# A change to a kernel

A Trainium2 kernel in raw Bass. Each change is traced through the code before it is run; then its result is given, and at the end why.

## The kernel

This version passes the check below. Parts that the changes do not touch are left out, as marked.

~~~python
from contextlib import ExitStack
import concourse.bass as bass
from concourse import mybir
ALU = mybir.AluOpType
ACT = mybir.ActivationFunctionType
AX = mybir.AxisListType.X
F32 = mybir.dt.float32
BF16 = mybir.dt.bfloat16
I32 = mybir.dt.int32
P = 128
NODES = 125
BIG = float(2.0 ** 100)
# ... lines 13 to 15 left out
KT = 4
GE = KT * P
def ds(start, n):
    return bass.ds(start, n)
def loop(eng, lo, hi, step=1):
    return eng.bass.Fori(lo, hi, step, engines=(eng.engine,), hint_back_edge=True)
def wait(eng, sem, value):
    if isinstance(value, int) and value <= 0:
        return
    eng.wait_ge(sem, value)
def wait_tick(eng, tick, sem, value):
    if isinstance(value, int) and value <= 0:
        return
    eng.wait_ge(sem, value)
    eng.sem_inc(tick, 1)
class Chain:
    def __init__(self, eng, sem, tick=None):
        self.eng, self.sem, self.tick, self.base, self.n = eng, sem, tick, 0, 0
    def __call__(self, ins):
        self.n += 1
        ins.then_inc(self.sem, 1)
        self.eng.wait_ge(self.sem, self.base + self.n)
    def mark(self, ins):
        self.n += 1
        ins.then_inc(self.sem, 1)
    def sync(self):
        self.eng.wait_ge(self.sem, self.base + self.n)
    def loop(self, hi, step, per, body):
        assert hi % step == 0
        before = self.base + self.n
        with loop(self.eng, 0, hi - step + 1, step) as i0:
            self.base, self.n = i0 * per + before, 0
            body(i0, step)
# ... lines 49 to 64 stand in the diff
        for u in range(count):
            body(i0 + u, u, flags(u), (lambda d, u=u: v[BLOCK_BACK + u - d]))
    steps(0, UNROLL, lambda u: tuple(u >= lag for lag in LAGS))
    before = link.base + link.n if link else 0
    with loop(eng, UNROLL, n - UNROLL + 1, UNROLL) as i0:
        if link:
            link.base, link.n = (i0 - UNROLL) * PER_GROUP + before, 0
        steps(i0, UNROLL, lambda u: (True,) * 4)
        assert not link or link.n == PER_GROUP * UNROLL, link.n
# ... lines 74 to 80 stand in the diff
    R = relT.shape[1]
    NB = N // NODES
    assert NB * NODES == N and NODES <= P and NB % 10 == 0 and NB <= 64
    PS = 125
    ES = E // PS
    CUTS = [0, ES * 2 // 25, ES * 6 // 25, ES * 11 // 25, ES * 18 // 25, ES]
    HIDDEN = ES * 23 // 25
    assert PS * ES == E and all(c % 32 == 0 for c in CUTS + [HIDDEN])
    NG0 = -(-(E + NB * (GE - 1)) // GE)
    NG = -(-NG0 // 8) * 8
    T1 = NG * KT
    MIN_ROUNDS = -(-(-(-E // GE)) // UNROLL)
    NGD = -(-(-(-E // GE)) // 8) * 8
# ... lines 94 to 103 stand in the diff
    PC = KC // 4
    RING = 4
    K_HIST = 2 * (RC // 3)
    HISTS = (TD - 8) // (2 * RC - K_HIST) // 8 * 8
    AB = 2 * NB + 2
    with ExitStack() as ctx:
        def sb(name, shape, dt=F32):
            return ctx.enter_context(nc.sbuf_tensor(name, shape, dt))
        def sem(name):
            return ctx.enter_context(nc.semaphore(name))
# ... lines 114 to 123 stand in the diff
        p12 = sb("p12", [P, 2 * R])
        group_block = sb("group_block", [P, BLOCK_LEAD + NG], I32)
        n_extra = sb("n_extra", [P, 1], I32)
        window0 = sb("window0", [P, NGD], I32)
        n_sweeps = sb("n_sweeps", [P, 1], I32)
        rel_dst = sb("rel_dst", [P, NGD, KT])
# ... lines 130 to 133 left out
        rec_e = sb("rec_e", [P, T1, 4], I32)
# ... lines 135 to 138 left out
        tick = sem("tick")
        staged = [sem(f"staged{h}") for h in range(2)]
        scattered = [sem(f"scattered{h}") for h in range(2)]
        def stage_scatter(sp, b, h):
            wait(sp, scattered[h], b * 256)
            t0 = b * 32 + h * 16
            sp.dma_start(stage_row[:, h, :], row[:, ds(t0, 16)]).then_inc(staged[h], 16)
            sp.dma_start(stage_rec[:, h].rearrange("p t f -> p (t f)"),
                         rec[:, ds(t0, 16), :].rearrange("p t f -> p (t f)")).then_inc(staged[h], 16)
        def scatter(pool, b, h):
            wait_tick(pool, tick, staged[h], b * 32 + 32)
# ... lines 150 to 153 left out
        with ExitStack() as ph:
            def sb1(name, shape, dt=F32):
                return ph.enter_context(nc.sbuf_tensor(name, shape, dt))
            def ps1(name, shape, dt=F32):
                return ph.enter_context(nc.psum_tensor(name, shape, dt))
            def sem1(name):
# ... lines 160 to 166 stand in the diff
            blk_b = sb1("blk_b", [PS, ES], BF16)
            one_b = sb1("one_b", [PS, ES], BF16)
            mask_b = sb1("mask_b", [PS, ES], BF16)
# ... lines 170 to 216 left out
            hot_rdy, hot_used = sem1("hot_rdy"), sem1("hot_used")
# ... lines 218 to 243 left out
            def _(pool):
                pool.iota(iota_i[:], pattern=[[1, 512]], base=0, channel_multiplier=0).then_inc(iota_rdy, 1)
                pool.iota(part_i[:], pattern=[[0, 1]], base=0, channel_multiplier=1).then_inc(iota_rdy, 1)
                pool.memset(grp_dst[:], PAD_DST).then_inc(grp_set, 1)
                pool.memset(grp_src[:], 0).then_inc(grp_set, 1)
                pool.wait_ge(row_rdy, 1)
                pool.wait_ge(rec_rdy, 3)
                pool.wait_ge(blank_st, 16)
                for h in range(2):
                    scatter(pool, 0, h)
                for start, end, c in parts:
                    pool.wait_ge(row_rdy, c + 1)
                    with loop(pool, max(1, start // 32), end // 32) as b:
                        for h in range(2):
                            scatter(pool, b, h)
# ... lines 259 to 358 left out
            def _(dve):
                link = Chain(dve, dv, dtick1)
                def block_of(to, nodes):
                    link(dve.tensor_scalar(to, nodes, 2.0 ** 14 / NODES, 64.0, ALU.mult, ALU.add))
                    link(dve.tensor_scalar(to, to, 14, None, ALU.logical_shift_right))
# ... lines 364 to 371 left out
                link(dve.memset(rec[:, :, 3], 0))
                dve.wait_ge(iota_rdy, 2)
                dve.tensor_copy(iota_b[:], iota_i[:, 0:256])
# ... lines 375 to 380 stand in the diff
                link(dve.tensor_scalar(tri[:], iota_f[:, 0:P], part_f[:], None, ALU.is_gt))
                dve.sem_inc(const_rdy, 1)
                dve.wait_ge(idx_ld, 48)
                block_of(row[:], idx_i[:, 0, :])
                link(dve.tensor_copy(blk_b[:], row[:]))
                dve.sem_inc(blk_rdy, 1)
                dve.scalar_tensor_tensor(out=rec[:, :, 0], in0=row[:], scalar=-float(NODES), in1=idx_i[:, 0, :],
                                         op0=ALU.mult, op1=ALU.add).then_inc(rec_rdy, 1)
# ... lines 389 to 397 left out
                dve.sem_inc(cnt_rdy, 1)
# ... lines 399 to 407 left out
                def place(b0, n):
# ... lines 409 to 411 left out
                    def add():
# ... lines 413 to 477 left out
                def hots(t, j):
                    wait(dve, hot_used, t - 7)
                    dve.tensor_scalar(lo_hot[:, j, :], iota_b[:, 0:P], lo_t[:, ds(t, 1)], None, ALU.is_equal)
                    dve.tensor_scalar(hi_hot[:, j, :], iota_b[:, 0:64], hi_t[:, ds(t, 1)], None, ALU.is_equal
                                      ).then_inc(hot_rdy, 1)
# ... lines 483 to 495 left out
                link(dve.scalar_tensor_tensor(out=rel_dst[:], in0=win_f[:].unsqueeze(2).broadcast_to([P, NGD, KT]),
                                              scalar=-float(NODES), in1=dst_t[:], op0=ALU.mult, op1=ALU.add))
                dve.wait_ge(hot_used, TD)
# ... lines 499 to 505 stand in the diff
        acc = sb("acc", [P, NB, C + 1])
        m_run = sb("m_run", [P, NB])
        inv = sb("inv", [P, NB])
        a_split = sb("a_split", [P, NB, 3, R], BF16)
        cuts4 = [(b, min(b + 4, NB)) for b in range(0, NB, 4)]
        half_cut = cuts4[len(cuts4) // 2][0]
        class Project:
            def __init__(self, ph, tag, src, rhs, k, cols, ready):
                self.src, self.rhs, self.k, self.cols, self.ready = src, rhs, k, cols, ready
                self.turned = ph.enter_context(nc.sbuf_tensor(f"turned_{tag}", [P, 2, 4, P], F32))
                self.ps_e = ph.enter_context(nc.psum_tensor(f"ps_e_{tag}", [P, 2, 4, P], F32))
                self.ps_a = ph.enter_context(nc.psum_tensor(f"ps_a_{tag}", [P, 2, 4, P], F32))
                self.turned_rdy, self.copied, self.made, self.taken = (
                    ph.enter_context(nc.semaphore(f"{n}_{tag}")) for n in ("turned_rdy", "copied", "made", "taken"))
            def tensor(self, pe):
                def product(i, lo, hi):
                    pe.wait_ge(self.copied, i + 1)
                    wait(pe, self.taken, i - 1)
                    for b in range(lo, hi):
                        mm = pe.matmul(self.ps_a[:, i % 2, b - lo, 0:self.cols], lhsT=self.turned[0:self.k, i % 2, b - lo, :],
                                       rhs=self.rhs[0:self.k, 0:self.cols], start=True, stop=True)
                    mm.then_inc(self.made, 1)
                for i, (lo, hi) in enumerate(cuts4):
                    pe.wait_ge(self.ready, 1 if hi <= half_cut else 2)
                    wait(pe, self.copied, i - 1)
                    for b in range(lo, hi):
                        mm = pe.transpose(self.ps_e[0:self.k, i % 2, b - lo, :], self.src[:, b, 0:self.k], ident_f[:])
                    mm.then_inc(self.turned_rdy, 1)
# ... lines 534 to 536 left out
            def scalar(self, act, take=None, then={}):
                for i, (lo, hi) in enumerate(cuts4):
# ... lines 539 to 541 left out
                    wait(act, self.made, i - 1)
                    act.activation(self.turned[0:self.k, i % 2, 0:hi - lo, :], self.ps_e[0:self.k, i % 2, 0:hi - lo, :],
                                   ACT.Copy).then_inc(self.copied, 1)
# ... lines 545 to 550 left out
                eng.wait_ge(self.made, i + 1)
                take(lo, hi, self.ps_a[:, i % 2, 0:hi - lo, 0:self.cols]).then_inc(self.taken, 1)
        class Tables:
# ... lines 554 to 560 stand in the diff
            def scalar(self, act, then={}):
                self.project.scalar(act, lambda lo, hi, ps: act.activation(self.a_all[:, lo:hi, :], ps, ACT.Copy), then)
# ... lines 563 to 577 stand in the diff
                    sp.dma_start(tab_d[self.hop][lo * NODES:hi * NODES].rearrange("(b p) w -> p b w", p=NODES),
                                 tab[0:NODES, lo:hi, :]
                                 ).then_inc(self.tab_st, 16)
                sp.wait_ge(self.tab_st, 32)
        with ExitStack() as ph:
            def sb2(name, shape, dt=F32):
                return ph.enter_context(nc.sbuf_tensor(name, shape, dt))
            def sem2(name):
                return ph.enter_context(nc.semaphore(name))
# ... lines 587 to 595 left out
            ps_p = ph.enter_context(nc.psum_tensor("ps_p", [P, 3, 128], F32))
            rows_rdy = sem2("rows_rdy")
# ... lines 598 to 600 left out
            block = ph.enter_context(nc.Block())
            @block.sync
            def _(sp):
                with loop(sp, HIDDEN // 32, ES // 32) as b:
                    for h in range(2):
                        stage_scatter(sp, b, h)
            @block.gpsimd
            def _(pool):
                with loop(pool, HIDDEN // 32, ES // 32) as b:
                    for h in range(2):
                        scatter(pool, b, h)
                for h in range(2):
                    pool.wait_ge(scattered[h], ES // 32 * 256)
            @block.tensor
            def _(pe):
                pe.wait_ge(fc_ld, 48)
                pe.matmul(ps_p[0:C, 0, 0:R], lhsT=fcw[:, 0:C], rhs=rel[:], start=True, stop=True)
                pe.matmul(ps_p[0:C, 1, 0:R], lhsT=fcw[:, C:2 * C], rhs=rel[:], start=True, stop=True)
                pe.matmul(ps_p[C:C + 1, 2, 0:R], lhsT=fcb[:], rhs=rel[:], start=True, stop=True).then_inc(p_rdy, 1)
                tables.tensor(pe)
# ... lines 621 to 650 left out
            def _(act):
                act.dma_start(fcw[:], fc_w).then_inc(fc_ld, 16)
                act.dma_start(fcb[:], fc_b).then_inc(fc_ld, 16)
                act.dma_start(rel[:], relT).then_inc(fc_ld, 16)
                gv = gate_d.rearrange("(m k) c -> m (k c)", m=2).rearrange("m (t i o) -> m t i o", t=3, o=C)
                for m, b in enumerate((b_ih, b_hh)):
                    for t in range(3):
                        act.dma_start(g_sb[:, m, t, :], gv[m, t]).then_inc(ld2, 16)
                    act.dma_start(b_sb[:, m], b.rearrange("(t i o) -> i t o", t=3, o=C)).then_inc(ld2, 16)
                act.dma_start(h0[:], h_mat).then_inc(ld2, 16)
                act.activation(dis[:], dis[:], ACT.Sqrt).then_inc(sq_rdy, 1)
                act.wait_ge(s_rdy, 1)
                act.activation(rz[:], rz[:], ACT.Sigmoid).then_inc(rz_rdy, 1)
                act.wait_ge(n_rdy, 1)
                act.activation(nn[:], nn[:], ACT.Tanh).then_inc(t_rdy, 1)
# ... lines 666 to 686 stand in the diff
            def wide(v):
                return v[:, lo:hi].unsqueeze(2).broadcast_to([P, hi - lo, C])
            emb, sq = tab[:, lo:hi, 0:C], acc[:, lo:hi, 0:C]
# ... lines 690 to 702 left out
        for hop in range(2):
            with ExitStack() as ph:
                def sbh(name, shape, dt=F32):
                    return ph.enter_context(nc.sbuf_tensor(f"{name}_{hop}", shape, dt))
                def psh(name, shape, dt=F32):
                    return ph.enter_context(nc.psum_tensor(f"{name}_{hop}", shape, dt))
                def semh(name):
                    return ph.enter_context(nc.semaphore(f"{name}_{hop}"))
                if hop:
                    with ExitStack() as st:
                        rows_rdy, dvt = semh("rows_rdy"), semh("dvt")
                        tables = Tables(st, hop, rows_rdy)
                        with nc.Block() as block:
                            @block.tensor
                            def _(pe):
                                tables.tensor(pe)
                            @block.scalar
                            def _(act):
                                norm_root(act, 1, *halves[0])
                                tables.scalar(act, {3: lambda: norm_root(act, 2, *halves[1])})
                            @block.vector
                            def _(dve):
                                link = Chain(dve, dvt)
                                for n, (lo, hi) in enumerate(halves):
                                    finish(dve, link, n + 1, lo, hi)
                                    dve.sem_inc(rows_rdy, 1)
                                dve.memset(acc[:], 0.0)
                                dve.memset(m_run[:], NO_SCORE)
                                tables.vector(dve, link)
                            @block.sync
                            def _(sp):
# ... lines 734 to 765 stand in the diff
                    return eng.value_load(n_extra[0:1, 0:1], min_val=0, max_val=NG // UNROLL - MIN_ROUNDS) + MIN_ROUNDS
                with nc.Block() as block:
                    @block.sync
                    def _(sp):
                        def half(it, h):
# ... lines 771 to 795 stand in the diff
                            g0 = it * 8 + h * 4
                            wait_tick(pool, tick, summed, g0 - 7)
                            wait_tick(pool, tick, staged[h], it * 16 + 16)
                            for g in range(4):
                                if g:
                                    wait_tick(pool, tick, summed, g0 + g - 7)
                                for k in range(KT):
# ... lines 803 to 806 left out
                                    ).then_inc(landed[h * 4 + g], 16)
# ... lines 808 to 813 left out
                    @block.tensor
                    def _(pe):
                        def turn_prob(g, p):
# ... lines 817 to 846 stand in the diff
                                mm = pe.matmul(ps_g[:, p, 0:C + 1], lhsT=prob[:, p, k * P:(k + 1) * P],
                                               rhs=rows[:, u, k, 0:C + 1], start=(k == 0), stop=(k == KT - 1))
# ... lines 849 to 884 stand in the diff
                                wait(act, added, g - 1)
                                act.activation(alpha[:, q:q + 1], m_diff[:, q:q + 1], ACT.Exp).then_inc(exp_rdy, 1)
                        pipelined(act, live(act) * UNROLL, body)
                    @block.vector
                    def _(dve):
# ... lines 890 to 944 stand in the diff
                                                         in1=ps_g[:, q, 0:C + 1], op0=ALU.mult, op1=ALU.add
                                                         ).then_inc(added, 1)
                        n = live(dve) * UNROLL
                        pipelined(dve, n, body, group_block, NB - 1, link)
                        dve.wait_ge(added, n)
                        dve.sem_inc(dtick, 1)
        with ExitStack() as ph:
            def sbl(name, shape, dt=F32):
                return ph.enter_context(nc.sbuf_tensor(name, shape, dt))
            def psl(name, shape, dt=F32):
                return ph.enter_context(nc.psum_tensor(name, shape, dt))
# ... lines 956 to 972 stand in the diff
                def wide(v):
                    return v[:, lo:hi].unsqueeze(2).broadcast_to([P, hi - lo, C])
                link(dve.tensor_reduce(mean[:, lo:hi], x0[:, lo:hi], AX, ALU.add))
# ... lines 976 to 979 left out
                dve.tensor_scalar(var[:, lo:hi], var[:, lo:hi], 1.0 / C, 1e-5, ALU.mult, ALU.add).then_inc(var_rdy, 1)
# ... lines 981 to 986 left out
            with ExitStack() as st:
                x_rdy, parts_rdy, y_st, dvy = map(seml, ("x_rdy", "parts_rdy", "y_st", "dvy"))
                times_w = Project(st, "y", x0, weight, C, C, x_rdy)
                with nc.Block() as block:
                    @block.vector
                    def _(dve):
# ... lines 993 to 1025 left out
                    def _(act):
                        norm_root(act, 3, *halves[0])
                        root(act, 1, *halves[0])
                        times_w.scalar(act, then={2: lambda: norm_root(act, 4, *halves[1]),
                                                  len(cuts4) // 2: lambda: root(act, 2, *halves[1])})
                    @block.tensor
                    def _(pe):
                        times_w.tensor(pe)
                    @block.sync
                    def _(sp):
                        for half, (lo, hi) in enumerate(halves):
                            sp.wait_ge(parts_rdy, half + 1)
                            sp.dma_start(y_d[lo * NODES:hi * NODES].rearrange("(b p) w -> p b w", p=NODES),
                                         y_parts[0:NODES, lo:hi].rearrange("p b j c -> p b (j c)")).then_inc(y_st, 16)
                        sp.wait_ge(y_st, 32)
# ... lines 1041 to 1047 left out
            with nc.Block() as block:
                @block.sync
                def _(sp):
                    sweeps = sp.value_load(n_sweeps[0:1, 0:1], min_val=1, max_val=NB // 2 + 1)
                    with loop(sp, 0, sweeps) as w:
                        with loop(sp, 0, NGD // 8) as it:
                            for h in range(2):
                                sp.wait_ge(summed, w * NGD + it * 8 + (h * 4 - 4 + AHEAD))
                                sp.dma_start(stage_idx[:, h, :], src_cols[:, ds(it * 8 + h * 4, 4), :]
                                             .rearrange("p g k -> p (g k)")).then_inc(staged[h], 16)
                    for n, (lo, hi) in enumerate(halves):
                        sp.wait_ge(fin_rdy, n + 1)
                        sp.dma_start(out[lo * NODES:hi * NODES].rearrange("(b p) c -> p b c", p=NODES),
                                     x0[0:NODES, lo:hi, :]).then_inc(out_st, 16)
                    sp.wait_ge(out_st, 32)
                @block.gpsimd
                def _(pool):
                    sweeps = pool.value_load(n_sweeps[0:1, 0:1], min_val=1, max_val=NB // 2 + 1)
                    with loop(pool, 0, sweeps) as w:
                        with loop(pool, 0, NGD // 8) as it:
                            for h in range(2):
                                f0 = w * NGD + it * 8 + h * 4
                                wait_tick(pool, tick, summed, f0 - 3 + AHEAD)
                                wait_tick(pool, tick, staged[h], (w * (NGD // 8) + it) * 16 + 16)
                                for g in range(4):
                                    if g:
                                        wait_tick(pool, tick, summed, f0 + g - 3 + AHEAD)
                                    for k in range(KT):
# ... lines 1076 to 1079 left out
                                        ).then_inc(landed[g], 16)
                @block.tensor
                def _(pe):
                    pe.sem_inc(summed, AHEAD)
                    sweeps = pe.value_load(n_sweeps[0:1, 0:1], min_val=1, max_val=NB // 2 + 1)
                    with loop(pe, 0, sweeps) as w:
                        with loop(pe, 0, NGD - 3, 4) as i0:
                            for u in range(4):
                                f = w * NGD + i0 + u
                                pe.wait_ge(landed[u], (w * NGD + i0) * 16 + 64)
                                pe.wait_ge(near_rdy, f + 1)
                                pe.wait_ge(added, f - 1 + AHEAD)
# ... lines 1092 to 1099 stand in the diff
                @block.vector
                def _(dve):
                    link = Chain(dve, dvl)
                    dve.sem_inc(added, AHEAD)
                    sweeps = dve.value_load(n_sweeps[0:1, 0:1], min_val=1, max_val=NB // 2 + 1)
# ... lines 1105 to 1111 stand in the diff
                        first = dve.value_load(window0[0:1, ds(i, 1)], min_val=0, max_val=NB - 1)
                        t = total[0:NODES, ds(first + w * 2, 2), :]
                        dve.wait_ge(summed, f + 1 + AHEAD)
                        dve.wait_ge(added, f + AHEAD)
                        dve.tensor_tensor(t, t, ps_g[0:NODES, u % 2, 0:2 * C].rearrange("p (j c) -> p j c", j=2), ALU.add).then_inc(added, 1)
                    with loop(dve, 0, sweeps) as w:
# ... lines 1118 to 1127 left out
                        dve.tensor_scalar(rel_dst[:], rel_dst[:], -2.0 * NODES, None, ALU.add).then_inc(dvl, 1)
                        dve.wait_ge(dvl, w + 1)
                        dve.sem_inc(dtick_l, 1)
# ... lines 1131 to 1140 left out
                def _(act):
                    for n, (lo, hi) in enumerate(halves):
                        root(act, 3 + n, lo, hi)
# ... lines 1144 to 1166 left out
~~~

## The check

Each version is built for the chip and then run in the instruction-level simulator with its race detector on. The run must end, and the outputs must be finite and agree with the reference within bounds. A version can fail by a data race, a semaphore race, a deadlock, NaN or inf, wrong values, a read of memory that it has not written, or a refusal by the build. The simulator fills memory that was never written with NaN and refuses most reads of bytes that still belong to an earlier tile. The race detector takes semaphore waits and drains, with what follows from them, as order. Queue order serves between TensorE's matmuls and transposes, except in the row-tile case below; on another engine it does not order a compute instruction's write after an earlier compute instruction's read, whatever the distance. It also counts as data races, when nothing orders them, two engines on one PSUM bank and 32-partition quadrant, reads included; two matmuls from different row tiles of one tiling mode into one bank and quadrant; and two Pool instructions in which different Q7 cores both read or both write the same 16 partitions, the cores being counted from each operand's start partition. A wait on an engine's compute instruction covers its earlier compute instructions. Most reads of SBUF or PSUM bytes last written under another tensor's name are refused, padding included.

## Change 1, to the kernel above

~~~diff
--- before.py
+++ after.py
@@ -49,16 +49,17 @@
             self.eng.sem_inc(self.tick, 1)
             assert self.n == per * step, (self.n, per)
         self.base, self.n = before + hi * per, 0
-BLOCK_BACK = 4
+BLOCK_BACK = 6
 def blocks_from(eng, table, i0, n, top):
     _, v = eng.bass.values_load_multi_w_load_instructions(
         table[0:1, ds(i0 + BLOCK_LEAD - BLOCK_BACK, n + BLOCK_BACK)], engines=(eng.engine,), min_val=0, max_val=top,
         skip_runtime_bounds_check_because="the table is held below the number of blocks")
     return v
 BLOCK_LEAD = 8
-LAGS = (0, 1, 3, 4)
+LAGS = (0, 1, 4, 5)
 LAG = LAGS[-1]
 UNROLL = 8
+LO_AHEAD = 5
 def pipelined(eng, n, body, table=None, top=0, link=None):
     def steps(i0, count, flags):
         v = blocks_from(eng, table, i0, UNROLL if count == UNROLL else 0, top) if table is not None else None
@@ -74,7 +75,7 @@
     if link:
         link.base, link.n = (n - UNROLL) * PER_GROUP + before, 0
     steps(n, LAG, lambda u: tuple(u < lag for lag in LAGS))
-PER_GROUP = 7
+PER_GROUP = 8
 def gnn_kernel(nc, x, src, dst, typ, relT, fc_w, fc_b, w_ih, w_hh, h_col, h_mat, b_ih, b_hh, out):
     N, C = x.shape
     E = src.shape[0]
@@ -94,10 +95,8 @@
     GP = NGD // 4
     GLAST = E // GE
     TD = NGD * KT
+    W = 128
     ONE, SC = C, C + 1
-    W = SC + 3 * R // 2
-    SB = 2 * SC
-    assert 3 * R % 2 == 0
     FLAT = C * C
     KC = FLAT // P
     RC = 3 * FLAT // 512
@@ -114,10 +113,13 @@
         rec_d = nc.dram_tensor("rec_d", (P * T1, 4), I32).ap()
         tab_d = [nc.dram_tensor(f"tab{h}_d", (N, W), F32).ap() for h in range(2)]
         y_d = nc.dram_tensor("y_d", (N, 3 * C), BF16).ap()
-        s_d = [nc.dram_tensor(f"s{h}_d", (4, GE), F32).ap() for h in range(2)]
+        s_d = [nc.dram_tensor(f"s{h}_d", (8, GE), F32).ap() for h in range(2)]
+        lo_d = nc.dram_tensor("lo_d", (NG, GE), BF16).ap()
         gate_d = nc.dram_tensor("gate_d", (2 * RC, 512), F32).ap()
         iota_f = sb("iota_f", [P, 512])
         iota_b = sb("iota_b", [P, 256], BF16)
+        part_f = sb("part_f", [P, 1])
+        wins = sb("wins", [P, 2, P], BF16)
         ident_f = sb("ident_f", [P, P])
         ident_b = sb("ident_b", [P, P], BF16)
         x0 = sb("x0", [P, NB, C])
@@ -160,7 +162,6 @@
                 return ph.enter_context(nc.semaphore(name))
             iota_i = sb1("iota_i", [P, 512], I32)
             part_i = sb1("part_i", [P, 1], I32)
-            part_f = sb1("part_f", [P, 1])
             tri = sb1("tri", [P, P])
             ones = sb1("ones", [P, P])
             idx_i = sb1("idx_i", [PS, 3, ES], I32)
@@ -375,6 +376,9 @@
                 dve.tensor_copy(iota_f[:], iota_i[:])
                 link(dve.tensor_copy(part_f[:], part_i[:]))
                 link.mark(dve.tensor_scalar(ident_f[:], iota_f[:, 0:P], part_f[:], None, ALU.is_equal))
+                link(dve.memset(wins[:], -2.0 ** 20))
+                for j in range(2):
+                    link.mark(dve.tensor_scalar(wins[:, j, 0:NODES], iota_f[:, 0:NODES], float(j * NODES), None, ALU.add))
                 link.mark(dve.tensor_scalar(ident_b[:], iota_f[:, 0:P], part_f[:], None, ALU.is_equal))
                 link.mark(dve.tensor_scalar(half_off[:], iota_f[:, 0:NB], -1.0, 0.5, ALU.mult, ALU.add))
                 link.mark(dve.memset(sides[:, NB:NB + 1], -float(ES)))
@@ -499,7 +503,6 @@
                 link(dve.tensor_scalar(deg[:], ps_deg[:, 0:NB], 1.0, None, ALU.add))
                 link(dve.tensor_copy(dis[:], deg[:]))
         tab = sb("tab", [P, NB, W])
-        tab_b = tab[:].rearrange("p b w -> p (b w)").bitcast(BF16).rearrange("p (b w) -> p b w", b=NB)
         lo_e = sb("lo_e", [P, T1])
         typ_e = sb("typ_e", [P, T1])
         dst_e = sb("dst_e", [P, T1], I32)
@@ -554,7 +557,7 @@
             def __init__(self, ph, hop, rows_rdy):
                 self.hop = hop
                 self.a_all = ph.enter_context(nc.sbuf_tensor(f"a_all_{hop}", [P, NB, 2 * R], F32))
-                self.project = Project(ph, hop, tab, p12, C + 1, 2 * R, rows_rdy)
+                self.project = Project(ph, hop, tab, p12, P, 2 * R, rows_rdy)
                 self.tab_rdy, self.tab_st = (ph.enter_context(nc.semaphore(f"{n}_{hop}")) for n in ("tab_rdy", "tab_st"))
             def tensor(self, pe):
                 self.project.tensor(pe)
@@ -563,15 +566,12 @@
             def vector(self, dve, link):
                 for half, (lo, hi) in enumerate(((0, half_cut), (half_cut, NB))):
                     dve.wait_ge(self.project.taken, len(cuts4) // 2 if half == 0 else len(cuts4))
-                    tails = [tab_b[:, lo:hi, SB + j * R:SB + (j + 1) * R] for j in range(3)]
-                    heads = [a_split[:, lo:hi, j, :] for j in range(3)]
-                    for a, parts in ((self.a_all[:, lo:hi, R:2 * R], tails), (self.a_all[:, lo:hi, 0:R], heads)):
-                        for j in range(2):
-                            link(dve.tensor_copy(parts[j], a))
-                            link(dve.tensor_tensor(a, a, parts[j], ALU.subtract))
-                        link(dve.tensor_copy(parts[2], a))
-                        if parts is tails:
-                            dve.sem_inc(self.tab_rdy, 1)
+                    a = self.a_all[:, lo:hi, 0:R]
+                    dve.tensor_copy(tab[:, lo:hi, SC:SC + R], self.a_all[:, lo:hi, R:2 * R]).then_inc(self.tab_rdy, 1)
+                    for j in range(3):
+                        link(dve.tensor_copy(a_split[:, lo:hi, j, :], a))
+                        if j < 2:
+                            link(dve.tensor_tensor(a, a, a_split[:, lo:hi, j, :], ALU.subtract))
             def sync(self, sp):
                 for half, (lo, hi) in enumerate(((0, half_cut), (half_cut, NB))):
                     sp.wait_ge(self.tab_rdy, half + 1)
@@ -666,21 +666,39 @@
                 tables.scalar(act)
                 tables.sync(act)
         with ExitStack() as ph:
-            rec_ld = ph.enter_context(nc.semaphore("rec_ld"))
+            rec_ld, lo_rdy, lo_turned, lo_kept, lo_st = (ph.enter_context(nc.semaphore(n)) for n in (
+                "rec_ld", "lo_rdy", "lo_turned", "lo_kept", "lo_st"))
+            CHUNKS = T1 // P
+            assert CHUNKS * P == T1
+            lo_rows = ph.enter_context(nc.sbuf_tensor("lo_rows", [P, CHUNKS, P], BF16))
+            ps_lo = ph.enter_context(nc.psum_tensor("ps_lo", [P, 2, 512], F32))
             block = ph.enter_context(nc.Block())
             @block.sync
             def _(sp):
                 sp.dma_start(rec_e[:].rearrange("p t f -> p (t f)"), rec_d.rearrange("(p t) f -> p (t f)", p=P)
                              ).then_inc(rec_ld, 16)
+                sp.wait_ge(lo_kept, CHUNKS)
+                sp.dma_start(lo_d.rearrange("g (k e) -> (g k) e", k=KT).rearrange("(c t) e -> t c e", t=P), lo_rows[:]
+                             ).then_inc(lo_st, 16)
+                sp.wait_ge(lo_st, 16)
             @block.vector
             def _(dve):
                 dve.wait_ge(rec_ld, 16)
+                dve.tensor_copy(lo_e[:], rec_e[:, :, 0]).then_inc(lo_rdy, 1)
                 dve.tensor_copy(dst_e[:], rec_e[:, :, 1])
-                dve.tensor_copy(lo_e[:], rec_e[:, :, 0])
+            @block.tensor
+            def _(pe):
+                pe.wait_ge(lo_rdy, 1)
+                for c in range(CHUNKS):
+                    wait(pe, lo_kept, c - 1)
+                    pe.transpose(ps_lo[:, c % 2, 0:P], lo_e[:, c * P:(c + 1) * P], ident_f[:]).then_inc(lo_turned, 1)
             @block.scalar
             def _(act):
                 act.wait_ge(rec_ld, 16)
                 act.activation(typ_e[:], rec_e[:, :, 2], ACT.Copy)
+                for c in range(CHUNKS):
+                    act.wait_ge(lo_turned, c + 1)
+                    act.activation(lo_rows[:, c, :], ps_lo[:, c % 2, 0:P], ACT.Copy).then_inc(lo_kept, 1)
         norm_sq, norm_rdy = sem("norm_sq"), sem("norm_rdy")
         halves = ((0, half_cut), (half_cut, NB))
         def finish(dve, step, n, lo, hi):
@@ -734,32 +752,30 @@
                                 tables.sync(sp)
                 stage_idx = sbh("stage_idx", [P, 2, 16], I32)
                 rows = sbh("rows", [P, 8, KT, W])
-                hot = sbh("hot", [P, 2, KT, P], BF16)
+                lo_wide = sbh("lo_wide", [P, 8, GE], BF16)
                 hot_t = sbh("hot_t", [P, 2, GE], BF16)
-                lower = sbh("lower", [P, 4, GE], BF16)
-                s_wide = sbh("s_wide", [P, 4, GE])
-                rows_b = rows[:].rearrange("p u k w -> p (u k w)").bitcast(BF16).rearrange(
-                    "p (u k w) -> p u k w", u=8, k=KT)
+                lower = sbh("lower", [P, 8, GE], BF16)
+                x_sum = sbh("x_sum", [P, KT, R])
                 picked = sbh("picked", [P, KT, R])
                 s_raw = sbh("s_raw", [P, 2, KT])
                 score = sbh("score", [P, 4, KT])
+                s_wide = sbh("s_wide", [P, 4, GE])
                 masked = sbh("masked", [P, 2, GE])
+                m_old = sbh("m_old", [P, 2])
                 m_new = sbh("m_new", [P, 2])
-                m_old = sbh("m_old", [P, 2])
                 m_neg = sbh("m_neg", [P, 2])
                 m_diff = sbh("m_diff", [P, 2])
                 alpha = sbh("alpha", [P, 2])
                 prob_t = sbh("prob_t", [P, 2, GE])
                 prob = sbh("prob", [P, 2, GE])
-                ps_hot = psh("ps_hot", [P, 2 * GE], BF16)
                 ps_x = psh("ps_x", [P, 2, 512])
                 ps_p = psh("ps_p", [P, GE])
                 ps_g = psh("ps_g", [P, 2, 512])
-                (hot_rdy, hot_turned, hot_t_rdy, lower_rdy, x_rdy, score_rdy, s_out, s_in, masked_rdy, exp_rdy, p_turned,
-                 prob_rdy, summed, added, tick, dvh) = map(semh, (
-                     "hot_rdy", "hot_turned", "hot_t_rdy", "lower_rdy", "x_rdy", "score_rdy", "s_out", "s_in", "masked_rdy",
-                     "exp_rdy", "p_turned", "prob_rdy", "summed", "added", "tick", "dvh"))
-                dtick, sp_tick = semh("dtick"), semh("sp_tick")
+                (lo_in, hot_t_rdy, lower_rdy, x_rdy, score_rdy, s_out, s_in, masked_rdy, exp_rdy, p_turned,
+                 prob_rdy, summed, added, tick, sp_tick, dvh) = map(semh, (
+                     "lo_in", "hot_t_rdy", "lower_rdy", "x_rdy", "score_rdy", "s_out", "s_in", "masked_rdy",
+                     "exp_rdy", "p_turned", "prob_rdy", "summed", "added", "tick", "sp_tick", "dvh"))
+                dtick = semh("dtick")
                 landed = [semh(f"landed{i}") for i in range(8)]
                 staged = [semh(f"staged{h}") for h in range(2)]
                 def live(eng):
@@ -771,25 +787,38 @@
                             for g in range(4):
                                 wait(sp, landed[h * 4 + g], it * 64)
                             sp.dma_start(stage_idx[:, h, :], dst_e[:, ds((it * 8 + h * 4) * KT, 16)]).then_inc(staged[h], 16)
-                        def spread(g, u):
-                            slot = u % 4
+                        def head_rows(g, u):
+                            wait(sp, lower_rdy, g - 7)
+                            sp.dma_start(lo_wide[:, u % 8, :], lo_d[ds(g, 1), :].broadcast_to([P, GE])).then_inc(lo_in, 16)
+                        def store_score(g, u):
                             wait_tick(sp, sp_tick, score_rdy, g + 1)
+                            wait(sp, s_in, (g - 7) * 16)
+                            sp.dma_start(s_d[hop][u].rearrange("(k p) -> p k", k=KT), score[:, u % 4, :],
+                                         allow_slow_non_contiguous=True).then_inc(s_out, 16)
+                        def spread_score(g, u):
+                            wait_tick(sp, sp_tick, s_out, g * 16 + 16)
                             wait(sp, masked_rdy, g - 3)
-                            sp.dma_start(s_d[hop][slot].rearrange("(p k) -> p k", k=KT), score[:, slot, :]).then_inc(s_out, 16)
-                            wait(sp, s_out, g * 16 + 16)
-                            sp.dma_start(s_wide[:, slot, :], s_d[hop][slot:slot + 1].broadcast_to([P, GE])).then_inc(s_in, 16)
-                        def round_of(it, after=True):
+                            sp.dma_start(s_wide[:, u % 4, :], s_d[hop][u:u + 1].broadcast_to([P, GE])).then_inc(s_in, 16)
+                        def round_of(it, first=False, last=False):
                             for u in range(8):
-                                spread(it * 8 + u, u)
-                                if after and u % 4 == 3:
+                                g = it * 8 + u
+                                store_score(g, u)
+                                if not (first and u == 0):
+                                    spread_score(g - 1, (u - 1) % 8)
+                                if not last or u + LO_AHEAD < 8:
+                                    head_rows(g + LO_AHEAD, u + LO_AHEAD)
+                                if not last and u % 4 == 3:
                                     half(it + 1, u // 4)
                         rounds = live(sp)
                         for h in range(2):
                             half(0, h)
-                        round_of(0)
+                        for g in range(LO_AHEAD):
+                            head_rows(g, g)
+                        round_of(0, first=True)
                         with loop(sp, 1, rounds - 1) as it:
                             round_of(it)
-                        round_of(rounds - 1, after=False)
+                        round_of(rounds - 1, last=True)
+                        spread_score(rounds * 8 - 1, 7)
                     @block.gpsimd
                     def _(pool):
                         def half(it, h):
@@ -817,30 +846,20 @@
                             wait(pe, exp_rdy, g + 1)
                             wait(pe, prob_rdy, g)
                             for k in range(KT):
-                                mm = pe.transpose(ps_p[:, k * P:(k + 1) * P],
-                                                  prob_t[:, p, :].rearrange("h (e k) -> h e k", k=KT)[:, :, k], ident_f[:])
+                                mm = pe.transpose(ps_p[:, k * P:(k + 1) * P], prob_t[:, p, k * P:(k + 1) * P],
+                                                  ident_f[:])
                             mm.then_inc(p_turned, 1)
-                        def turn_hot(g, p):
-                            wait(pe, hot_rdy, g + 1)
-                            wait(pe, lower_rdy, g)
-                            for k in range(KT):
-                                mm = pe.transpose(ps_hot[:, k * P:(k + 1) * P], hot[:, p, k, :], ident_b[:])
-                            mm.then_inc(hot_turned, 1)
                         def scores(g, p, u, bb):
-                            wait(pe, landed[u], (g - u) * 8 + 64)
                             wait(pe, hot_t_rdy, g + 1)
                             wait(pe, score_rdy, g - 1)
                             for k in range(KT):
                                 for j in range(3):
-                                    pe.matmul(ps_x[:, p, k * R:(k + 1) * R], lhsT=hot_t[:, p, k * P:(k + 1) * P],
+                                    mm = pe.matmul(ps_x[:, p, k * R:(k + 1) * R], lhsT=hot_t[:, p, k * P:(k + 1) * P],
                                               rhs=a_split[:, ds(bb, 1), j, :].rearrange("p a r -> p (a r)"),
-                                              start=(k == 0 and j == 0), stop=False, skip_group_check=True)
-                            for j in range(3):
-                                mm = pe.matmul(ps_x[:, p, 0:KT * R], lhsT=ident_b[:],
-                                               rhs=rows_b[:, u, :, SB + j * R:SB + (j + 1) * R],
-                                               start=False, stop=(j == 2), skip_group_check=True)
+                                              start=(j == 0), stop=(j == 2))
                             mm.then_inc(x_rdy, 1)
                         def sums(g, p, u):
+                            wait(pe, landed[u], (g - u) * 8 + 64)
                             wait(pe, prob_rdy, g + 1)
                             wait(pe, added, g - 1)
                             for k in range(KT):
@@ -849,36 +868,24 @@
                             mm.then_inc(summed, 1)
                         def body(i, u, stages, block_of):
                             _, a, b, c = stages
-                            if a:
-                                turn_hot(i - 1, (u - 1) % 2)
                             if c:
-                                turn_prob(i - 4, u % 2)
+                                turn_prob(i - 5, (u - 5) % 2)
                             if a:
                                 scores(i - 1, (u - 1) % 2, (u - 1) % 8, block_of(1))
                             if c:
-                                sums(i - 4, u % 2, (u - 4) % 8)
+                                sums(i - 5, (u - 5) % 2, (u - 5) % 8)
                         pipelined(pe, live(pe) * UNROLL, body, group_block, NB - 1)
                     @block.scalar
                     def _(act):
                         def body(i, u, stages, _):
                             _, a, b, c = stages
-                            p = (u - 1) % 2
-                            if a:
-                                g = i - 1
-                                wait(act, hot_turned, g + 1)
-                                wait(act, x_rdy, g - 1)
-                                act.activation(hot_t[:, p, :], ps_hot[:, 0:GE], ACT.Copy).then_inc(hot_t_rdy, 1)
-                                wait(act, masked_rdy, g - 3)
-                                act.activation(lower[:, (u - 1) % 4, :].rearrange("h (e k) -> h k e", k=KT),
-                                               ps_hot[:, 0:GE].rearrange("h (k e) -> h k e", k=KT), ACT.Copy,
-                                               bias=-BIG, scale=BIG).then_inc(lower_rdy, 1)
                             if c:
-                                g, q = i - 4, u % 2
+                                g, q = i - 5, (u - 5) % 2
                                 wait(act, p_turned, g + 1)
                                 wait(act, summed, g - 1)
                                 act.activation(prob[:, q, :], ps_p[:], ACT.Copy).then_inc(prob_rdy, 1)
                             if b:
-                                g, q = i - 3, (u - 3) % 2
+                                g, q = i - 4, (u - 4) % 2
                                 wait(act, masked_rdy, g + 1)
                                 wait(act, p_turned, g - 1)
                                 act.activation(prob_t[:, q, :], masked[:, q, :], ACT.Exp, bias=m_neg[:, q:q + 1])
@@ -890,55 +897,52 @@
                         link = Chain(dve, dvh)
                         def body(i, u, stages, block_of):
                             z, a, b, c = stages
+                            if z:
+                                wait(dve, lo_in, i * 16 + 16)
+                                wait(dve, x_rdy, i - 1)
+                                dve.tensor_scalar(hot_t[:, u % 2, :], lo_wide[:, u % 8, :], part_f[:], None, ALU.is_equal
+                                                  ).then_inc(hot_t_rdy, 1)
+                                dve.tensor_scalar(lower[:, u % 8, :], lo_wide[:, u % 8, :], part_f[:], -BIG, ALU.not_equal,
+                                                  ALU.mult).then_inc(lower_rdy, 1)
                             if b:
-                                g, p = i - 3, (u - 3) % 2
-                                m_of = m_run[:, ds(block_of(3), 1)]
+                                g, p = i - 4, (u - 4) % 2
+                                m_of = m_run[:, ds(block_of(4), 1)]
                                 wait(dve, lower_rdy, g + 1)
                                 wait(dve, exp_rdy, g - 1)
                                 wait(dve, s_in, g * 16 + 16)
                                 link.sync()
                                 link(dve.tensor_scalar(m_old[:, p:p + 1], m_of, 1.0, None, ALU.mult))
                                 dve.sem_inc(dtick, 1)
-                                link.mark(dve.tensor_tensor_reduce(masked[:, p, :], lower[:, (u - 3) % 4, :],
-                                                                   s_wide[:, (u - 3) % 4, :], 1.0, m_old[:, p:p + 1],
+                                link.mark(dve.tensor_tensor_reduce(masked[:, p, :], lower[:, (u - 4) % 8, :],
+                                                                   s_wide[:, (u - 4) % 4, :], 1.0, m_old[:, p:p + 1],
                                                                    ALU.add, ALU.max, m_new[:, p:p + 1]))
-                            def one_hot(k, last=False):
-                                if z:
-                                    ins = dve.tensor_scalar(hot[:, u % 2, k, :], iota_b[:, 0:P],
-                                                            lo_e[:, ds(i * KT + k, 1)], None, ALU.is_equal)
-                                    if last:
-                                        ins.then_inc(hot_rdy, 1)
-                            if z:
-                                wait(dve, hot_turned, i - 1)
-                            one_hot(0)
-                            one_hot(1)
+                            if a:
+                                g, q = i - 1, (u - 1) % 2
+                                wait(dve, landed[(u - 1) % 8], (g - (u - 1) % 8) * 8 + 64)
+                                wait(dve, x_rdy, g + 1)
+                                link.mark(dve.tensor_tensor(x_sum[:], ps_x[:, q, 0:KT * R].rearrange("p (k r) -> p k r", k=KT),
+                                                            rows[:, (u - 1) % 8, :, SC:SC + R], ALU.add))
+                            if a or b:
+                                link.sync()
                             if b:
-                                link.sync()
                                 dve.tensor_tensor(m_diff[:, p:p + 1], m_old[:, p:p + 1], m_new[:, p:p + 1], ALU.subtract)
                                 dve.tensor_scalar(m_neg[:, p:p + 1], m_new[:, p:p + 1], -1.0, None, ALU.mult
                                                   ).then_inc(masked_rdy, 1)
-                            one_hot(2)
-                            one_hot(3, last=True)
-                            if b:
-                                wait(dve, masked_rdy, g + 1)
                                 link.mark(dve.tensor_scalar(m_of, m_new[:, p:p + 1], 1.0, None, ALU.mult))
                             if a:
-                                g, q = i - 1, (u - 1) % 2
-                                wait(dve, x_rdy, g + 1)
                                 for k in range(KT):
-                                    ins = dve.scalar_tensor_tensor(
+                                    link.mark(dve.scalar_tensor_tensor(
                                         out=picked[:, k, :], in0=iota_f[:, 0:R], scalar=typ_e[:, ds(g * KT + k, 1)],
-                                        in1=ps_x[:, q, k * R:(k + 1) * R], op0=ALU.is_equal, op1=ALU.mult,
-                                        accum_out=s_raw[:, q, k:k + 1])
-                                    link.mark(ins)
+                                        in1=x_sum[:, k, :], op0=ALU.is_equal, op1=ALU.mult,
+                                        accum_out=s_raw[:, q, k:k + 1]))
                                 wait(dve, s_out, g * 16 - 48)
                                 link.sync()
                                 dve.scalar_tensor_tensor(out=score[:, (u - 1) % 4, :], in0=s_raw[:, q, :], scalar=0.2,
                                                          in1=s_raw[:, q, :], op0=ALU.mult, op1=ALU.max
                                                          ).then_inc(score_rdy, 1)
                             if c:
-                                g, q = i - 4, u % 2
-                                sums_of = acc[:, ds(block_of(4), 1), :].rearrange("p a c -> p (a c)")
+                                g, q = i - 5, (u - 5) % 2
+                                sums_of = acc[:, ds(block_of(5), 1), :].rearrange("p a c -> p (a c)")
                                 wait(dve, summed, g + 1)
                                 wait(dve, added, g)
                                 dve.scalar_tensor_tensor(out=sums_of, in0=sums_of, scalar=alpha[:, q:q + 1],
@@ -956,17 +960,17 @@
             def seml(name):
                 return ph.enter_context(nc.semaphore(name))
             y = sbl("y", [P, NB, C])
+            total = sbl("total", [P, AB, C])
+            y_rest = total[:, 0:NB, :]
             y_parts = rec_e[:].rearrange("p t f -> p (t f)").bitcast(BF16)[:, 0:NB * 3 * C].rearrange(
                 "p (b j c) -> p b j c", b=NB, j=3)
-            total = sbl("total", [P, AB, C])
-            y_rest = total[:, 0:NB, :]
             cen = acc[:, :, 0:C]
             ssq = tab[:, :, 0:C]
             mean = sbl("mean", [P, NB])
             var = sbl("var", [P, NB])
             rows = sbl("y_rows", [P, 4, KT, 3, C], BF16)
             stage_idx = sbl("stage_src", [P, 2, 16], I32)
-            near = a_split[:].rearrange("p b j r -> p (b j r)")[:, 0:2 * KT * 2 * NODES].rearrange(
+            near = a_split[:].rearrange("p b j r -> p (b j r)")[:, 0:2 * KT * 2 * P].rearrange(
                 "p (u k n) -> p u k n", u=2, k=KT)
             var_rdy, sd_rdy = seml("var_rdy"), seml("sd_rdy")
             def layernorm(dve, link, n, lo=0, hi=NB):
@@ -1092,8 +1096,8 @@
                                 for j in range(2):
                                     for k in range(KT):
                                         for s in range(3):
-                                            mm = pe.matmul(ps_g[0:NODES, u % 2, j * C:(j + 1) * C],
-                                                           lhsT=near[:, u % 2, k, j * NODES:(j + 1) * NODES],
+                                            mm = pe.matmul(ps_g[:, u % 2, j * C:(j + 1) * C],
+                                                           lhsT=near[:, u % 2, k, j * P:(j + 1) * P],
                                                            rhs=rows[:, u, k, s, :], start=(k == 0 and s == 0),
                                                            stop=(k == KT - 1 and s == 2))
                                 mm.then_inc(summed, 1)
@@ -1105,7 +1109,7 @@
                     def windows(i, f, u):
                         dve.wait_ge(summed, f - 1 + AHEAD)
                         for k in range(KT):
-                            ins = dve.tensor_scalar(near[:, u % 2, k, :], iota_b[:, 0:2 * NODES], rel_dst[:, ds(i, 1), k],
+                            ins = dve.tensor_scalar(near[:, u % 2, k, :], wins[:].rearrange("p j n -> p (j n)"), rel_dst[:, ds(i, 1), k],
                                                     None, ALU.is_equal)
                         ins.then_inc(near_rdy, 1)
                     def add(i, f, w, u):
~~~

### Trace

**1. Hunks in order.**
- `BLOCK_BACK` 4 to 6, `LAGS` to (0, 1, 4, 5), new `LO_AHEAD = 5`, `PER_GROUP` 7 to 8.
- `W` becomes 128; `SB` and `tab_b` go.
- `s_d` grows to 8 rows; new `lo_d`, `wins`; `part_f` moves to the outer scope.
- `wins` is filled in the first DVE block.
- `Project` for the tables takes k = `P` instead of `C + 1`; `Tables.vector` stores one fp32 copy in `tab[..., SC:SC+R]`.
- A new phase turns `lo_e` into `lo_rows`, then `lo_d`, with PSUM `ps_lo` and four new semaphores.
- In the hops, `hot`, `ps_hot`, `hot_rdy` and `hot_turned` go; `lo_wide`, `x_sum`, `lo_in` come; `lower` has 8 slots.
- SP, PE, ACT and DVE bodies are rewritten; `near` becomes 256 wide, with 128 output partitions.

**2. Does the new lag reach outside the block table?** `steps(0, ...)` loads from column 0 + 8 - 6 = 2, inside the lead. The drain loads six values; at u = 0..4 and d = 5 it uses v[1..5], and d = 1 at u = 0 uses v[5]. All exist. Columns 2 and 3 are newly loaded, and their writer is in left-out lines; the values are unused by the flags there.

**3. Does the chain count agree?** With all flags true, DVE makes m_old 1, reduce 1, x_sum 1, m_of 1, picked 4: 8 in all. `assert not link or link.n == PER_GROUP * UNROLL` holds with 64.

**4. Widened read of `tab` and `p12`.** `self.src[:, b, 0:self.k]` now reads columns C+1 to 127, and `rhs=self.rhs[0:self.k, ...]` reads all 128 rows of `p12`. The printed vector line writes only SC to SC+R-1, after the projection. Columns beyond SC+R also go to DRAM. Their first writes, if any, lie in left-out lines (587 to 595, 621 to 650). `p12` is declared `[P, 2 * R]`, and a transpose over 128 partitions already needs the rows past 125, so a whole fill is plausible but not shown. This stays open.

**5. Is `tab` overwritten while PE still reads it?** DVE waits `project.taken` for the half and writes only that half. `taken` follows `made`, which follows `copied`, which follows `turned_rdy`. Closed.

**6. The lo phase.** The transpose gives lo_rows[t, c, e] = lo_e[e, 128c + t]; the store puts it in row 128c + t of `(g k) e`, so group g holds k*128 + e. At c = 2 PE waits `lo_kept` 1, so bank 0 has been read. ACT reads bank 0 while PE writes bank 1. Transposes stay fp32, as the Trainium skill's PSUM page demands of a PE transpose (input dtype out). SP waits `lo_st` before the block ends.

**7. `assert CHUNKS * P == T1`.** T1 is 4·NG and NG is a multiple of 8, so T1 is only surely a multiple of 32. The assert needs NG % 32 == 0. The cuts suggest ES as a multiple of 800, hence E = 100000·m. For m = 1, NB = 40: (100000 + 20440)/512 rounds up to 236, NG = 240, T1 = 960, which is 7.5 chunks. NB = 60 gives NG = 256 and 8 chunks; m = 2 with NB = 50 gives NG = 448 and 14. N and E are not printed, so this is a real risk that the page cannot settle.

**8. `lo_in` with several loads in flight.** `head_rows(0..4)` all raise `lo_in`; DVE waits 16 first. The Trainium skill's DMA page warns that two DMAs sharing a semaphore can fill each other's count. In the earlier code `s_in` of g and g+1 could likewise be outstanding before DVE waited on g, and that version passed the detector. That bears on the check, not on the chip, so some doubt remains.

**9. Slot reuse.**
- `lo_wide`: SP waits `lower_rdy` g - 7, so group g - 8 is consumed, the earlier `hot_t` op included.
- `hot_t`: DVE waits `x_rdy` i - 1, so scores of i - 2 are done.
- `lower`, 8 slots: read by the reduce at lag 4, which `link.sync()` covers before reuse.
- `score`: `s_out` at g*16 - 48 covers group g - 4.
- `s_d`: `s_in` at (g - 7)*16 covers group g - 8.
- `s_wide`: `masked_rdy` g - 3 covers group g - 4, after the synced reduce.

**10. DVE neighbours.** `x_sum` is overwritten one iteration after `picked` reads it; those four are marked and synced before the score. `m_of` is read by m_old, which is linked, then written; the next read stands behind `link.sync()`. `m_old` of slot p is rewritten after `wait(dve, exp_rdy, g - 1)`, which follows `masked_rdy`, so after m_diff. The removed `masked_rdy` wait guarded only m_new, now covered by the sync before m_diff.

**11. PSUM.** `scores` waits `score_rdy` g - 1, so bank p was read by x_sum of g - 2. Each k group starts and stops before the next starts; a clear touches bits, not data, so finished sums survive. x_sum has one PSUM input, as the PSUM page allows. `rows` is now read on DVE after `landed[(u-1)%8]`; for g = 8 the count is 64 + 64 = 128, right. The next gather waits `summed`, which follows x_sum through score, exp and prob.

**12. Deadlock?** For `store_score(g)` DVE must reach iteration g + 1. That needs `lo_in` of g + 1, issued at g - 4; `s_in` of g - 3, issued after `store_score(g - 2)`; and `x_rdy` of g. PE at iteration g + 1 first turns g - 4, masked by DVE at iteration g. At the end `spread_score(rounds*8 - 1, 7)` supplies the last `s_in`. `half(it + 1, h)` follows u = 3 and u = 7, whose gathers have landed. No cycle.

**13. Values.** Order k*128 + e is used alike by `lo_d`, `s_d` through `(k p)`, and the prob slices. `lower` is 0 or -BIG. `wins` holds 0 to 249, exact in bf16, and -2^20 in the pads. `near` needs 2048 elements of `a_split`; NB·3·R is not printed.

**14. Weighing.** The printed synchronization closes everywhere except for the shared `lo_in` count. Two doubts hang on unseen facts: the chunk assert and the fill of `tab` and `p12`. The assert would be met first, at build. The riskiest new access is the `lo_wide` refill, closed by `wait(sp, lower_rdy, g - 7)`. The forecast is a pass, with a refused build the likeliest alternative.

Verdict before the run: it passes the check (chance of passing: 57 in 100).

### Result

The version failed with a semaphore race.

~~~text
SemaphoreRace: DVE (I-6462) waits for semaphore $160 lo_in_0 >= 16, which can be met by SP (I-4614) (incremented it to 16) and also by SP (I-4618) (incremented it to 80): on hardware the wait may pass after either.
~~~

## Why change 1 failed

Another version passed the same check. Against the failing version:

~~~diff
--- before.py
+++ after.py
@@ -59,7 +59,7 @@
 LAGS = (0, 1, 4, 5)
 LAG = LAGS[-1]
 UNROLL = 8
-LO_AHEAD = 5
+LO_AHEAD = 3
 def pipelined(eng, n, body, table=None, top=0, link=None):
     def steps(i0, count, flags):
         v = blocks_from(eng, table, i0, UNROLL if count == UNROLL else 0, top) if table is not None else None
@@ -771,11 +771,12 @@
                 ps_x = psh("ps_x", [P, 2, 512])
                 ps_p = psh("ps_p", [P, GE])
                 ps_g = psh("ps_g", [P, 2, 512])
-                (lo_in, hot_t_rdy, lower_rdy, x_rdy, score_rdy, s_out, s_in, masked_rdy, exp_rdy, p_turned,
+                (hot_t_rdy, lower_rdy, x_rdy, score_rdy, masked_rdy, exp_rdy, p_turned,
                  prob_rdy, summed, added, tick, sp_tick, dvh) = map(semh, (
-                     "lo_in", "hot_t_rdy", "lower_rdy", "x_rdy", "score_rdy", "s_out", "s_in", "masked_rdy",
+                     "hot_t_rdy", "lower_rdy", "x_rdy", "score_rdy", "masked_rdy",
                      "exp_rdy", "p_turned", "prob_rdy", "summed", "added", "tick", "sp_tick", "dvh"))
                 dtick = semh("dtick")
+                lo_in, s_out, s_in = semh("lo_in"), semh("s_out"), semh("s_in")
                 landed = [semh(f"landed{i}") for i in range(8)]
                 staged = [semh(f"staged{h}") for h in range(2)]
                 def live(eng):
@@ -788,15 +789,17 @@
                                 wait(sp, landed[h * 4 + g], it * 64)
                             sp.dma_start(stage_idx[:, h, :], dst_e[:, ds((it * 8 + h * 4) * KT, 16)]).then_inc(staged[h], 16)
                         def head_rows(g, u):
+                            wait_tick(sp, sp_tick, lo_in, g * 16)
                             wait(sp, lower_rdy, g - 7)
                             sp.dma_start(lo_wide[:, u % 8, :], lo_d[ds(g, 1), :].broadcast_to([P, GE])).then_inc(lo_in, 16)
                         def store_score(g, u):
                             wait_tick(sp, sp_tick, score_rdy, g + 1)
-                            wait(sp, s_in, (g - 7) * 16)
+                            wait(sp, s_out, g * 16)
                             sp.dma_start(s_d[hop][u].rearrange("(k p) -> p k", k=KT), score[:, u % 4, :],
                                          allow_slow_non_contiguous=True).then_inc(s_out, 16)
                         def spread_score(g, u):
                             wait_tick(sp, sp_tick, s_out, g * 16 + 16)
+                            wait_tick(sp, sp_tick, s_in, g * 16)
                             wait(sp, masked_rdy, g - 3)
                             sp.dma_start(s_wide[:, u % 4, :], s_d[hop][u:u + 1].broadcast_to([P, GE])).then_inc(s_in, 16)
                         def round_of(it, first=False, last=False):
~~~

The race is on `lo_in`, the semaphore named in the message. The SP prologue `for g in range(LO_AHEAD): head_rows(g, g)` starts five DMAs, each with `.then_inc(lo_in, 16)`. `wait(sp, lower_rdy, g - 7)` is skipped for g = 0 to 4, so nothing separates them. Their totals are 16, 32, 48, 64 and 80. The message's 16 and 80 make I-4614 and I-4618 the first and the fifth. DVE at i = 0 executes `wait(dve, lo_in, i * 16 + 16)`, and increments of any of the five can supply that 16.

The rule stands in the message and on the Trainium skill's DMA page: a DMA's increment arrives as up to 16 separate +1s, so DMAs in flight on one semaphore can fill each other's count.

The repair's `wait_tick(sp, sp_tick, lo_in, g * 16)` in `head_rows` starts a load only after all earlier ones have landed, so a count of g*16 + 16 belongs to group g. That is a cure. `LO_AHEAD = 3` alone would leave three loads in flight. The added `s_out` and `s_in` waits do likewise for the score transfers.

A chip would be harmed: by that page the wait could pass with part of `lo_wide` stale, and `hot_t` and `lower` would be built from it.

The trace in hindsight. Step 8 found the place, "`head_rows(0..4)` all raise `lo_in`; DVE waits 16 first", and cited the right warning, then discounted it because `s_in` "could likewise be outstanding" in a version that passed. That precedent does not match: in the earlier `spread`, `wait(sp, s_out, g * 16 + 16)`, on a store issued after the previous `s_in` transfer, stood before the next one. The printed prologue has five increments and no effective wait between them, which was enough to forecast a semaphore race.

Its remark that the earlier pass "bears on the check, not on the chip" was sound, since the warning describes the chip; the error was to let that pass outweigh the warning.

Step 9 closed `score` and `s_d` by DMA counts alone (`s_out` and `s_in`). In the failing version `store_score(g)` is issued before `spread_score(g - 1)` waits for the previous store's `s_out`, and no wait separates successive `s_in` transfers. Those counts are open to the same mixing, so step 14's "closes everywhere except" is too wide. The repair adds waits for both.

Step 7's assert was no fault: the build reached a run, and the passing version keeps it.

To carry over. When a change prefetches several DMAs onto one semaphore, count how many can be in flight at the consumer's first wait; unless each start is ordered after the earlier full count or after the consumer's wait for it, or each has its own semaphore, an intermediate count identifies no transfer.
